# A change to a kernel

A Trainium2 kernel in raw Bass. Each change is traced through the code before it is run; then its result is given, and at the end why.

## The kernel

This version passes the check below. Parts that the changes do not touch are left out, as marked.

~~~python
import concourse.bass as bass
from concourse import mybir
from contextlib import ExitStack
def vit_block_kernel(
    nc: bass.Bass,
    patches: bass.AP,
    tok_w: bass.AP,
    wq: bass.AP,
    wk: bass.AP,
    wv: bass.AP,
    wo: bass.AP,
    bo: bass.AP,
# ... lines 13 to 19 left out
):
# ... lines 21 to 28 left out
    P = 128
    TT, _, DC, _ = patches.shape
    TOK = TT * P
    H = tok_w.shape[1]
    HC = H // P
    INNER = wq.shape[1]
    DH = 64
    HEADS = INNER // DH
    IC = INNER // P
    SEQ = 16
    QUAD = 32
    NQ = P // QUAD
    E = gate_w.shape[1]
    TOPK = 2
    FC = ffn // P
    F = ffn
    EW = expert_w.shape[2]
    O_W1, O_W2, O_WG = 0, HC * F, 2 * HC * F
    O_B1 = O_WG + FC * F
    O_B2 = O_B1 + FC
    O_W3 = O_B2 + FC
    O_BG = O_W3 + FC * H
    OVER = (TOK * TOPK - 1) // P
    BLOCKS = E + OVER
    ITERS = BLOCKS + 1
    EXTRA = ITERS + 2 - E
    SCALE = 1.0 / ((1.0 / H ** 0.5) * (DC * P) ** 0.5)
    EPS = 1e-5
    BETA = 1.0 / DH ** 0.5
    MASKED = -3.0e38
    CONSTS = 21
    ctx = ExitStack()
    with ctx:
        def sb(name, shape, dt=f32):
            return ctx.enter_context(nc.sbuf_tensor(name, shape, dt))
        def sem(name):
            return ctx.enter_context(nc.semaphore(name))
# ... lines 66 to 74 stand in the diff
        ew = sb("ew", [P, 2, EW])
        b3_sb = sb("b3_sb", [P, 2, H])
        hbuf = sb("hbuf", [P, TT, H])
        nrm = sb("nrm", [P, TT, H])
        stats = sb("stats", [P, TT, 6])
        mv = sb("mv", [P, TT, 2])
        lnv = sb("lnv", [P, TT])
        rough = sb("rough", [P, TT])
        newton = sb("newton", [P, TT, 2])
        rstd = sb("rstd", [P, TT])
        nT = sb("nT", [P, HC, TOK])
# ... lines 86 to 95 left out
        ixf = sb("ixf", [P, TOPK, TT])
        iotai = sb("iotai", [P, P], i32)
        iota = sb("iota", [P, P])
        prowi = sb("prowi", [P, 1], i32)
        prow = sb("prow", [P, 2])
        pick = sb("pick", [P, TOPK, TT, E])
# ... lines 102 to 113 left out
        pickslot = sb("pickslot", [P, TOPK, TT, E])
        slotf = sb("slotf", [P, TOPK, TT])
        sloti = sb("sloti", [P, TOPK, TT], u32)
        jle = sb("jle", [P, EXTRA, E])
        etab = sb("etab", [P, E + EXTRA])
        etabi = sb("etabi", [P, E + EXTRA], i32)
        nbf = sb("nbf", [P, 1])
        nbi = sb("nbi", [P, 1], i32)
        gdiff = sb("gdiff", [P, TT])
        gth = sb("gth", [P, TT])
        prob = sb("prob", [P, TOPK, TT])
        rank = sb("rank", [P, TT, E])
# ... lines 126 to 148 stand in the diff
        p_x1, p_x2, p_gat, p_g, p_y = psA[:, 0, :], psA[:, 1, :], psB[:, 0, :], psB[:, 1, :], psC[:, 0, 0:H]
        x_loaded = [sem(f"x_loaded{t}") for t in range(TT)]
        tw_loaded, wv_loaded, wq_loaded, wk_loaded, wo_loaded, small_loaded = (
            sem(n) for n in ("tw_loaded", "wv_loaded", "wq_loaded", "wk_loaded", "wo_loaded", "small_loaded"))
        w12_loaded, wg_loaded, w3_loaded = ([sem(f"{n}{i}") for i in range(2)] for n in ("w12_loaded", "wg_loaded", "w3_loaded"))
        const_ready = sem("const_ready")
        tok_done, h_ready, stats_done, var_ready, ln_ready, rough_ready, newton_ready, rstd_ready, nrm_ready, nTp_done, nT_ready = (
            sem(n) for n in ("tok_done", "h_ready", "stats_done", "var_ready", "ln_ready", "rough_ready", "newton_ready", "rstd_ready", "nrm_ready", "nTp_done", "nT_ready"))
        v_done, v_evac, q_done, q_evac, k_done, k_evac = (
            sem(n) for n in ("v_done", "v_evac", "q_done", "q_evac", "k_done", "k_evac"))
        sc_done, sc_evac, mx_ready, sub_ready, exp_ready, rs_ready, rr_ready, p_ready, pT_ready = (
            sem(n) for n in ("sc_done", "sc_evac", "mx_ready", "sub_ready", "exp_ready", "rs_ready", "rr_ready", "p_ready", "pT_ready"))
        pv_done, o_ready, oTp_done, oT_ready, wo_done, hb_ready = (
            sem(n) for n in ("pv_done", "o_ready", "oTp_done", "oT_ready", "wo_done", "hb_ready"))
        lg_done, lg_ready, m8_ready, ix_ready, pick_ready, both_ready, absent_ready, cum_done, route, table_ready, slots_ready = (
# ... lines 164 to 175 stand in the diff
        rel_renewed = sem("rel_renewed")
        mix_ready, out_ready, out_stored = sem("mix_ready"), sem("out_ready"), sem("out_stored")
        block = ctx.enter_context(nc.Block())
        def fixed(b):
            return isinstance(b, int)
        def at_least(engine, signal, count):
            if not fixed(count) or count >= 1:
                engine.wait_ge(signal, count)
        def guarded(engine, n_blocks, block_no, stage, *args):
            if fixed(block_no) and block_no < E:
                if block_no >= 0:
                    stage(block_no, *args)
            else:
                with engine.If(n_blocks > block_no):
                    stage(block_no, *args)
        @block.sync
        def _(sp):
            sp.dma_start(tw_sb[:], tok_w.rearrange("(c p) h -> p c h", p=P)).then_inc(tw_loaded, 16)
            for t in range(TT):
                sp.dma_start(x_sb[:, t], patches[t]).then_inc(x_loaded[t], 16)
            sp.dma_start(wv_sb[:], wv.rearrange("(c p) n -> p c n", p=P)).then_inc(wv_loaded, 16)
            sp.dma_start(wq_sb[:], wq.rearrange("(c p) n -> p c n", p=P)).then_inc(wq_loaded, 16)
            sp.dma_start(wk_sb[:], wk.rearrange("(c p) n -> p c n", p=P)).then_inc(wk_loaded, 16)
            sp.dma_start(wo_sb[:], wo.rearrange("(c p) n -> p c n", p=P)).then_inc(wo_loaded, 16)
            def expert(b):
                return b if fixed(b) else sp.value_load(etabi[0:1, bass.ds(b, 1)], min_val=0, max_val=E - 1)
            def load(e, par, lo, hi, signal):
                sp.dma_start(ew[:, par, lo:hi], expert_w[bass.ds(e, 1), :, lo:hi].rearrange("e p n -> (e p) n")
                             ).then_inc(signal[par], 16)
            def load_w12(b, par):
                load(expert(b), par, 0, O_WG, w12_loaded)
            def load_wg(b, par):
                load(expert(b), par, O_WG, O_W3, wg_loaded)
            def load_w3(b, par):
                e = expert(b)
                load(e, par, O_W3, EW, w3_loaded)
                sp.dma_start(b3_sb[:, par], b3[bass.ds(e, 1), :].rearrange("e h -> (e h)").partition_broadcast(P)
                             ).then_inc(w3_loaded[par], 16)
            for b in range(2):
                load_w12(b, b)
# ... lines 216 to 229 stand in the diff
                sp.wait_ge(y_ready, b + 1)
                sp.dma_start(slot_rows[bass.ds(b * P, P), :], ysb[:, par]).then_inc(y_stored[par], 16)
            sp.wait_ge(rows_zeroed, 16)
            def turn(k, par, n_blocks=None):
                guarded(sp, n_blocks, k + 2, next_w12, par)
                if not fixed(k) or k >= 1:
                    guarded(sp, n_blocks, k + 1, next_wg, 1 - par)
                guarded(sp, n_blocks, k - 2, store_y, par)
                if not fixed(k) or k >= 2:
                    guarded(sp, n_blocks, k, next_w3, par)
            for k in range(4):
                turn(k, k % 2)
            sp.wait_ge(table_ready, 1)
            n_blocks = sp.value_load(nbi[0:1, 0:1], min_val=E, max_val=BLOCKS)
            with sp.Fori(2, ITERS // 2) as i:
                for par in range(2):
                    turn(2 * i + par, par, n_blocks)
            guarded(sp, n_blocks, BLOCKS - 1, store_y, (BLOCKS - 1) % 2)
            for t in range(TT):
                sp.wait_ge(out_ready, t + 1)
                sp.dma_start(out[t * P:(t + 1) * P, :], hbuf[:, t]).then_inc(out_stored, 16)
            sp.wait_ge(out_stored, 16 * TT)
        @block.gpsimd
        def _(pool):
# ... lines 254 to 258 left out
            nc.gpsimd.iota(iotai[:], pattern=[[1, P]], base=0, channel_multiplier=0).then_inc(const_ready, 1)
            nc.gpsimd.iota(prowi[:], pattern=[[0, 1]], base=0, channel_multiplier=1).then_inc(const_ready, 1)
# ... lines 261 to 270 left out
                pool.wait_ge(const_ready, 11 + q)
                nc.gpsimd.affine_select(out=m, in_=m, compare_op=ALU.is_ge, fill=MASKED, base=0,
                                        pattern=[[-1, QUAD]], channel_multiplier=1).then_inc(const_ready, 1)
            for q in range(NQ):
                m = mask[q * QUAD:(q + 1) * QUAD, 0:SEQ]
                pool.wait_ge(const_ready, 15 + q)
                nc.gpsimd.affine_select(out=m, in_=m, compare_op=ALU.is_gt, fill=MASKED, base=SEQ,
                                        pattern=[[0, SEQ]], channel_multiplier=-1).then_inc(const_ready, 1)
            pool.wait_ge(const_ready, 19)
# ... lines 280 to 300 stand in the diff
                guarded(pool, n_blocks, b, stored)
            pool.wait_ge(slots_ready, 1)
            for t in range(TT):
                for k in range(TOPK):
                    nc.gpsimd.indirect_dma_start(
                        out=ysel[:, k, t, :], out_offset=None, in_=slot_rows,
                        in_offset=bass.IndirectOffsetOnAxis(ap=sloti[:, k, t:t + 1], axis=0),
                        bounds_check=BLOCKS * P - 1, oob_is_err=True).then_inc(ysel_loaded[t], 16)
        @block.scalar
        def _(act):
# ... lines 311 to 314 left out
            act.dma_start(slot_rows[E * P:BLOCKS * P, :].rearrange("(b p) h -> p b h", p=P),
                          zrow[:].rearrange("p (a h) -> p a h", a=1).broadcast_to([P, OVER, H])).then_inc(rows_zeroed, 16)
            def deviation(n):
                t = n % TT
                act.wait_ge(var_ready, n + 1)
                nc.scalar.activation(lnv[:, t:t + 1], mv[:, t, 1:2], ACT.Ln, bias=eps_c[:]).then_inc(ln_ready, 1)
                act.wait_ge(ln_ready, n + 1)
                nc.scalar.activation(rough[:, t:t + 1], lnv[:, t:t + 1], ACT.Exp, scale=-0.5).then_inc(rough_ready, 1)
            def transposed_out(n, bank):
                act.wait_ge(nTp_done, n + 1)
                t = n % TT
                nc.scalar.activation(nT[:, :, t * P:(t + 1) * P], bank[:, t % 2, 0:HC * P].rearrange("p (c n) -> p c n", c=HC),
                                     ACT.Copy).then_inc(nT_ready, 1)
            for t in range(TT):
                act.wait_ge(tok_done, t + 1)
                nc.scalar.activation(hbuf[:, t], psA[:, t % 2, 0:H], ACT.Copy, scale=SCALE).then_inc(h_ready, 1)
                deviation(t)
            for t in range(TT):
                transposed_out(t, psB)
            for c in range(IC):
                act.wait_ge(q_done, c + 1)
                nc.scalar.activation(qT[:, c], psC[:, 2 * (c % 2), :], ACT.Copy, scale=BETA).then_inc(q_evac, 1)
            def exponentials(t):
                act.wait_ge(sub_ready, t + 1)
                nc.scalar.activation(sc[:, t % 2], sc[:, t % 2], ACT.Exp).then_inc(exp_ready, 1)
            def heads_out(t):
                act.wait_ge(pv_done, t + 1)
# ... lines 342 to 383 stand in the diff
            transposed_out(TT + 1, psA)
            transposed_out(TT + 2, psA)
            deviation(TT + 3)
# ... lines 387 to 395 stand in the diff
                at_least(act, z_ready, b)
# ... lines 397 to 431 stand in the diff
            with act.Fori(2, ITERS // 2) as i:
                for par in range(2):
                    turn(2 * i + par, par, n_blocks)
        @block.vector
        def _(dve):
            def layer_norm(n, source_ready, source_count):
                t = n % TT
                dve.wait_ge(source_ready, source_count)
                nc.vector.bn_stats(stats[:, t], hbuf[:, t]).then_inc(stats_done, 1)
                dve.wait_ge(stats_done, n + 1)
                nc.vector.bn_aggr(mv[:, t], stats[:, t]).then_inc(var_ready, 1)
            def layer_norm_end(n):
# ... lines 444 to 455 left out
                nc.vector.tensor_scalar(nrm[:, t], hbuf[:, t], mv[:, t, 0:1], rstd[:, t:t + 1], ALU.subtract, ALU.mult
                                        ).then_inc(nrm_ready, 1)
            def values_out(t):
                dve.wait_ge(v_done, t + 1)
                nc.vector.tensor_copy(v_sb[:, t], psC[:, 2 * (t % 2):2 * (t % 2) + 2, :].rearrange("p a n -> p (a n)")
# ... lines 461 to 470 left out
            nc.vector.tensor_scalar(sbase[:], iota[:, 0:E], float(P), None, ALU.mult).then_inc(route, 1)
            for c in range(IC):
                dve.wait_ge(k_done, c + 1)
                nc.vector.tensor_copy(kT[:, c], psC[:, 2 * (c % 2) + 1, :]).then_inc(k_evac, 1)
            def scores_out(t):
                b = t % 2
                dve.wait_ge(sc_done, t + 1)
                if t >= 2:
                    dve.wait_ge(pT_ready, t - 1)
                nc.vector.tensor_tensor(sc[:, b].rearrange("p (u c) k -> p u c k", u=2),
                                        psA[:, :, 0:IC * QUAD].rearrange("p u (c k) -> p u c k", c=IC),
                                        mask[:].rearrange("p (a b k) -> p a b k", a=1, b=1).broadcast_to([P, 2, IC, QUAD]),
# ... lines 483 to 486 left out
                nc.vector.tensor_tensor(sc[:, b], sc[:, b], mx[:, b].rearrange("p (h a) -> p h a", a=1).broadcast_to([P, HEADS, QUAD]),
                                        ALU.subtract).then_inc(sub_ready, 1)
            def probabilities(t):
# ... lines 490 to 498 left out
                if t >= 2:
                    dve.wait_ge(pv_done, t - 1)
                nc.vector.transpose(pT[:, b].rearrange("p h k -> p (h k)"), sc[:, b].rearrange("p h k -> p (h k)")
                                    ).then_inc(pT_ready, 1)
            def heads_transposed(t):
                dve.wait_ge(oTp_done, t + 1)
                nc.vector.tensor_copy(oT[:, :, t * P:(t + 1) * P].rearrange("p (a c) n -> p a c n", a=2),
                                      psB[:].rearrange("p a (c n) -> p a c n", n=P)).then_inc(oT_ready, 1)
            def hidden_out(t):
                dve.wait_ge(wo_done, t + 1)
                if t == 0:
# ... lines 510 to 532 stand in the diff
                dve.wait_ge(nh_ready, t + 1)
                nc.vector.tensor_tensor(nrm_parts[:, 1, t], nrm[:, t], nrm_parts[:, 0, t].bitcast(f32), ALU.subtract
                                        ).then_inc(nl_ready, 1)
            scores_out(0)
            values_out(2)
            probabilities(0)
# ... lines 539 to 549 stand in the diff
            scores_out(3)
            heads_transposed(1)
            probabilities(3)
            hidden_out(1)
            heads_transposed(2)
            layer_norm_end(TT + 1)
            norm_parts(1)
            hidden_out(2)
# ... lines 558 to 565 stand in the diff
                nc.vector.tensor_tensor(lg[:, t0:t1], psB[:, bank, 0:n * E].rearrange("p (t e) -> p t e", t=n),
                                        gb_sb[:].rearrange("p (a e) -> p a e", a=1).broadcast_to([P, n, E]), ALU.add
                                        ).then_inc(lg_ready, n)
                dve.wait_ge(lg_ready, t1)
                for t in range(t0, t1):
                    nc.vector.max(m8[:, t], lg[:, t]).then_inc(m8_ready, 1)
                for t in range(t0, t1):
                    dve.wait_ge(m8_ready, t + 1)
                    nc.vector.max_index(ix8[:, t], m8[:, t], lg[:, t]).then_inc(ix_ready, 1)
                dve.wait_ge(ix_ready, t1)
                nc.vector.tensor_copy(ixf[:, :, t0:t1], ix8[:, t0:t1, 0:TOPK].rearrange("p t k -> p k t")).then_inc(ixf_ready, n)
                dve.wait_ge(ixf_ready, t1)
                for k in range(TOPK):
                    nc.vector.tensor_tensor(pick[:, k, t0:t1], iota[:, 0:E].rearrange("p (a e) -> p a e", a=1).broadcast_to([P, n, E]),
                                            ixf[:, k, t0:t1].rearrange("p (t a) -> p t a", a=1).broadcast_to([P, n, E]),
                                            ALU.is_equal).then_inc(pick_ready, n)
                dve.wait_ge(pick_ready, TOPK * t1)
                nc.vector.tensor_tensor(both[:, t0:t1], pick[:, 0, t0:t1], pick[:, 1, t0:t1], ALU.add).then_inc(both_ready, n)
                dve.wait_ge(both_ready, t1)
                nc.vector.tensor_scalar(absent[:, t0:t1], both[:, t0:t1], -float(2 * TOK), float(2 * TOK), ALU.mult, ALU.add
# ... lines 586 to 598 left out
                return tile.rearrange("p (a e) -> p a e", a=1).broadcast_to([P, TT, E])
            def of_token(slots):
                for k in range(TOPK):
                    nc.vector.tensor_tensor(pickslot[:, k], pick[:, k], slots, ALU.mult).then_inc(route, 1)
                    chain[0] += 1
                dve.wait_ge(route, chain[0])
            dve.wait_ge(cum_done, 1)
            dve.wait_ge(absent_ready, TT)
# ... lines 607 to 647 stand in the diff
                if not fixed(b) or b >= 2:
# ... lines 649 to 661 stand in the diff
            step(nc.vector.tensor_copy(pos[:, TT], psC[:, 2, TT * E:(TT + 1) * E]))
            count = pos[:, TT]
            step(nc.vector.tensor_scalar(wk8[:, 0], count, float(P), None, ALU.is_gt))
            step(nc.vector.scalar_tensor_tensor(wk8[:, 1], count, float(2 * P), wk8[:, 0], ALU.is_gt, ALU.add))
            step(nc.vector.scalar_tensor_tensor(wk8[:, 2], count, float(3 * P), wk8[:, 1], ALU.is_gt, ALU.add))
            step(nc.vector.tensor_tensor_scan(cum[:], wk8[:, 2], zero8[:], 0.0, ALU.add, ALU.add))
            step(nc.vector.tensor_scalar(nbf[:], cum[:, E - 1:E], float(E), None, ALU.add))
            nc.vector.tensor_copy(nbi[:], nbf[:]).then_inc(route, 1)
            chain[0] += 1
            nc.vector.tensor_copy(etab[:, 0:E], iota[:, 0:E]).then_inc(route, 1)
            chain[0] += 1
            step(nc.vector.tensor_tensor(jle[:], cum[:].rearrange("p (a e) -> p a e", a=1).broadcast_to([P, EXTRA, E]),
                                         iota[:, 0:EXTRA].rearrange("p (j a) -> p j a", a=1).broadcast_to([P, EXTRA, E]), ALU.is_le))
# ... lines 675 to 677 left out
            step(nc.vector.tensor_tensor(obase[:], cum[:], wk8[:, 2], ALU.subtract))
            step(nc.vector.tensor_scalar(obase[:], obase[:], float(P), float((E - 1) * P), ALU.mult, ALU.add))
            step(nc.vector.tensor_tensor(obase[:], obase[:], sbase[:], ALU.subtract))
            step(nc.vector.tensor_scalar(over8[:], cumulated, float(P), None, ALU.is_ge))
            step(nc.vector.tensor_tensor(over8[:], over8[:], over_experts(obase[:]), ALU.mult))
            step(nc.vector.tensor_tensor(pos[:, 0:TT], cumulated, over_experts(sbase[:]), ALU.add))
            step(nc.vector.tensor_tensor(slot8[:], pos[:, 0:TT], over8[:], ALU.add))
            of_token(slot8[:])
            step(nc.vector.tensor_reduce(slotf[:], pickslot[:], AX.X, ALU.add))
# ... lines 687 to 696 stand in the diff
                    turn(2 * i + par, par, build_onehot, n_blocks)
            nc.vector.tensor_scalar(rel[:], slotf[:], -float(E * P), None, ALU.add).then_inc(rel_ready, 1)
# ... lines 699 to 705 stand in the diff
            nc.vector.tensor_scalar(prob[:, 1], gth[:], -0.5, 0.5, ALU.mult, ALU.add).then_inc(prob_step, 1)
            dve.wait_ge(prob_step, 3)
            for t in range(TT):
                dve.wait_ge(ysel_loaded[t], 16 * TOPK)
                nc.vector.scalar_tensor_tensor(hbuf[:, t], ysel[:, 0, t], prob[:, 0, t:t + 1], hbuf[:, t], ALU.mult, ALU.add
                                               ).then_inc(mix_ready, 1)
                dve.wait_ge(mix_ready, t + 1)
                nc.vector.scalar_tensor_tensor(hbuf[:, t], ysel[:, 1, t], prob[:, 1, t:t + 1], hbuf[:, t], ALU.mult, ALU.add
                                               ).then_inc(out_ready, 1)
        @block.tensor
        def _(pe):
            mm = nc.tensor.matmul
            pe.wait_ge(tw_loaded, 16)
            for t in range(TT):
# ... lines 720 to 722 left out
                for c in range(DC):
                    last = mm(psA[:, t % 2, 0:H], x_sb[:, t, c], tw_sb[:, c], start=(c == 0), stop=(c == DC - 1))
                last.then_inc(tok_done, 1)
            pe.wait_ge(const_ready, CONSTS)
            def transposes(n, bank):
# ... lines 728 to 731 left out
                for c in range(HC):
                    last = nc.tensor.transpose(bank[:, t % 2, c * P:(c + 1) * P], nrm[:, t, c * P:(c + 1) * P], ident[:])
                last.then_inc(nTp_done, 1)
            def values(t):
                pe.wait_ge(nT_ready, t + 1)
                if t >= 2:
                    pe.wait_ge(q_evac, IC - 3 + t)
                    pe.wait_ge(k_evac, IC - 3 + t)
                for a in range(2):
                    for c in range(HC):
                        last = mm(psC[:, 2 * (t % 2) + a, :], nT[:, c, t * P:(t + 1) * P],
                                  wv_sb[:, c, a * 512:(a + 1) * 512], start=(c == 0), stop=(c == HC - 1))
                last.then_inc(v_done, 1)
# ... lines 745 to 752 left out
            def project(c, w, bank, done, evacuated):
# ... lines 754 to 757 left out
                for a in range(HC):
                    last = mm(psC[:, bank, :], w[:, a, c * P:(c + 1) * P], nT[:, a, :], start=(a == 0), stop=(a == HC - 1))
                last.then_inc(done, 1)
            pe.wait_ge(wq_loaded, 16)
            pe.wait_ge(wk_loaded, 16)
            for c in range(IC):
                project(c, wq_sb, 2 * (c % 2), q_done, q_evac)
                project(c, wk_sb, 2 * (c % 2) + 1, k_done, k_evac)
            def scores(t):
                if t == 0:
                    pe.wait_ge(q_evac, IC)
                    pe.wait_ge(k_evac, IC)
                else:
                    pe.wait_ge(sc_evac, t)
                for c in range(IC):
                    for j in range(NQ):
                        tok = slice(t * P + j * QUAD, t * P + (j + 1) * QUAD)
                        for u in range(2):
                            last = mm(psA[j * QUAD:(j + 1) * QUAD, u, c * QUAD:(c + 1) * QUAD],
                                      qT[u * DH:(u + 1) * DH, c, tok], kT[u * DH:(u + 1) * DH, c, tok], start=True, stop=True)
                last.then_inc(sc_done, 1)
            def weigh_values(t):
# ... lines 780 to 784 left out
                for j in range(NQ):
                    quad = slice(j * QUAD, (j + 1) * QUAD)
                    for h in range(HEADS):
                        last = mm(psC[quad, 2 + h // IC, (h % IC) * DH:(h % IC + 1) * DH],
                                  pT[quad, t % 2, (h % 2) * IC + h // 2, :], v_sb[quad, t, h * DH:(h + 1) * DH],
                                  start=True, stop=True)
                last.then_inc(pv_done, 1)
            def transpose_heads(t):
# ... lines 793 to 795 left out
                for c in range(IC):
                    last = nc.tensor.transpose(psB[:, c // 4, (c % 4) * P:(c % 4 + 1) * P], o_tok[:, t % 2, c * P:(c + 1) * P], ident[:])
                last.then_inc(oTp_done, 1)
            def project_out(t):
# ... lines 800 to 802 left out
                for c in range(IC):
                    last = mm(psC[:, t % 2, 0:H], oT[:, c, t * P:(t + 1) * P], wo_sb[:, c], start=(c == 0), stop=(c == IC - 1))
                last.then_inc(wo_done, 1)
            def logits(t0, t1, bank):
                pe.wait_ge(nT_ready, TT + t1)
                for t in range(t0, t1):
                    for c in range(HC):
                        last = mm(psB[:, bank, (t - t0) * E:(t - t0 + 1) * E], nT[:, c, t * P:(t + 1) * P], gw_sb[:, c],
                                  start=(c == 0), stop=(c == HC - 1))
                last.then_inc(lg_done, 1)
# ... lines 813 to 834 left out
            project_out(3)
            transposes(TT + 2, psA)
            logits(0, TT - 1, 0)
            transposes(TT + 3, psA)
            logits(TT - 1, TT, 1)
            for t in range(TT + 1):
                pe.wait_ge(both_ready, min(t + 1, TT))
                for a in range(min(t + 1, TT)):
# ... lines 843 to 899 stand in the diff
            n_blocks = pe.value_load(nbi[0:1, 0:1], min_val=E, max_val=BLOCKS)
            with pe.Fori(2, ITERS // 2) as i:
                for par in range(2):
                    turn(2 * i + par, par, n_blocks)
            guarded(pe, n_blocks, BLOCKS - 1, down, (BLOCKS - 1) % 2)
def kernel(**inputs):
    import numpy as _np
    import concourse.bacc as _bacc
    from concourse import mybir as _mybir
    from concourse.bass_utils import run_bass_kernel_spmd as _run
    P, PATCH = 128, 16
# ... lines 911 to 934 left out
    for name, a in laid.items():
        a = _np.ascontiguousarray(a)
        arrays[f"in_{name}"] = a
        args.append(nc.dram_tensor(f"in_{name}", a.shape, _mybir.dt.from_np(a.dtype), kind="ExternalInput").ap())
    blocks = e + (2 * tokens - 1) // P
    args.append(nc.dram_tensor("slot_rows", (blocks * P, h), _mybir.dt.float32, kind="Internal").ap())
    args.append(nc.dram_tensor("out_0", (tokens, h), _mybir.dt.float32, kind="ExternalOutput").ap())
# ... lines 942 to 944 left out
~~~

## The check

Each version is built for the chip and then run in the instruction-level simulator with its race detector on. The run must end, and the outputs must be finite and agree with the reference within bounds. A version can fail by a data race, a semaphore race, a deadlock, NaN or inf, wrong values, a read of memory that it has not written, or a refusal by the build. The simulator fills memory that was never written with NaN and refuses most reads of bytes that still belong to an earlier tile.

## Change 1, to the kernel above

~~~diff
--- before.py
+++ after.py
@@ -66,9 +66,19 @@
         early = sb("early", [P, DC * (TOK + H)])
         x_sb = early[:, 0:DC * TOK].rearrange("p (t c n) -> p t c n", t=TT, c=DC)
         tw_sb = early[:, DC * TOK:DC * (TOK + H)].rearrange("p (c h) -> p c h", c=DC)
-        x2s, z, s = (early[:, a * F:(a + 1) * F].rearrange("p (c n) -> p c n", c=FC) for a in range(3))
+        x2s = early[:, 0:F].rearrange("p (c n) -> p c n", c=FC)
+        zT, sT = (early[:, a * F:(a + 2) * F].rearrange("p (b c n) -> p b c n", b=2, c=FC) for a in (1, 3))
         o_tok = early[:, 0:2 * INNER].rearrange("p (a n) -> p a n", a=2)
-        ysb = early[:, 3 * F:3 * F + 2 * H].rearrange("p (a h) -> p a h", a=2)
+        ysb = early[:, 5 * F:5 * F + 2 * H].rearrange("p (a h) -> p a h", a=2)
+        wq_sb = sb("wq_sb", [P, HC, INNER])
+        wk_sb = sb("wk_sb", [P, HC, INNER])
+        wv_sb = sb("wv_sb", [P, HC, INNER])
+        wo_sb = sb("wo_sb", [P, IC, H])
+        qT = sb("qT", [P, IC, TOK])
+        kT = sb("kT", [P, IC, TOK])
+        v_sb = sb("v_sb", [P, TT, INNER])
+        oT = sb("oT", [P, IC, TOK])
+        ysel = qT[:, 0:TOPK * TT * H // TOK, :].rearrange("p a n -> p (a n)").rearrange("p (k t h) -> p k t h", k=TOPK, t=TT)
         bo_sb = sb("bo_sb", [P, H])
         gw_sb = sb("gw_sb", [P, HC, E])
         gb_sb = sb("gb_sb", [P, E])
@@ -126,23 +136,10 @@
         rank_b = sb("rank_b", [P, 2, TT])
         nrm_parts = sb("nrm_parts", [P, 2, TT, H], f32r)
         rel = sb("rel", [P, TOPK, TT])
-        onehot = sb("onehot", [P, 2, TT, P], f32r)
+        onehot = sb("onehot", [P, TT, 2 * P], f32r)
         eps_c = sb("eps_c", [P, 1])
         zrow = sb("zrow", [P, H])
-        xT = sb("xT", [P, 2, 2, HC, P], f32r)
-        zT = sb("zT", [P, 2, 2, FC, P], f32r)
-        W = HC * INNER
-        with nc.sbuf_tensor("attention", [P, 12, W], f32) as attention:
-            (wq_sb, wk_sb, wv_sb), wo_sb = ([attention[:, a].rearrange("p (c n) -> p c n", c=HC) for a in range(3)],
-                                            attention[:, 3].rearrange("p (c n) -> p c n", c=IC))
-            qT, kT, oT = (attention[:, a:a + 2].rearrange("p a (c n) -> p (a c) n", n=TOK) for a in (4, 6, 10))
-            v_sb = attention[:, 8:10].rearrange("p a (t n) -> p (a t) n", n=INNER)
-        parts = sb("parts", [P, 11, W], f32r)
-        ysel = sb("ysel", [P, TOPK, TT, H])
-        sT = parts[:, 3, 0:4 * F].rearrange("p (b a c n) -> p b a c n", b=2, a=2, c=FC)
-        w12_parts = [(parts[:, 0, 0:2 * HC * F], parts[:, 1, 0:2 * HC * F]), (parts[:, 6, 0:2 * HC * F], parts[:, 7, 0:2 * HC * F])]
-        wg_parts = [(parts[:, 2, 0:FC * F], parts[:, 4, 0:FC * F]), (parts[:, 8, 0:FC * F], parts[:, 9, 0:FC * F])]
-        w3_parts = [(parts[:, a, 0:FC * H], parts[:, a, FC * H:2 * FC * H]) for a in (5, 10)]
+        xT = sb("xT", [P, HC, 2 * P])
         psA = ctx.enter_context(nc.psum_tensor("psA", [P, 2, 512], f32))
         psB = ctx.enter_context(nc.psum_tensor("psB", [P, 2, 512], f32))
         psC = ctx.enter_context(nc.psum_tensor("psC", [P, 4, 512], f32))
@@ -164,12 +161,10 @@
             sem(n) for n in ("lg_done", "lg_ready", "m8_ready", "ix_ready", "pick_ready", "both_ready", "absent_ready", "cum_done", "route", "table_ready", "slots_ready"))
         prob_step, gth_ready = sem("prob_step"), sem("gth_ready")
         h1_ready, ixf_ready = sem("h1_ready"), sem("ixf_ready")
-        rel_ready, hot_part, hot_ready, gat_done, xT_ready, up_done, x2_ready, z_ready, zh_ready, zl_ready = (
-            sem(n) for n in ("rel_ready", "hot_part", "hot_ready", "gat_done", "xT_ready", "up_done", "x2_ready", "z_ready", "zh_ready", "zl_ready"))
-        g_done, s_ready, sh_ready, sl_ready, y_done, y_ready, rank_ready, nh_ready, nl_ready = (
-            sem(n) for n in ("g_done", "s_ready", "sh_ready", "sl_ready", "y_done", "y_ready", "rank_ready", "nh_ready", "nl_ready"))
-        w12h_ready, w12l_ready, wgh_ready, wgl_ready, w3h_ready, w3l_ready = (
-            sem(n) for n in ("w12h_ready", "w12l_ready", "wgh_ready", "wgl_ready", "w3h_ready", "w3l_ready"))
+        rel_ready, hot_part, hot_ready, gat_done, xT_ready, up_done, x2_ready, z_ready = (
+            sem(n) for n in ("rel_ready", "hot_part", "hot_ready", "gat_done", "xT_ready", "up_done", "x2_ready", "z_ready"))
+        g_done, s_ready, y_done, y_ready, rank_ready, nh_ready, nl_ready = (
+            sem(n) for n in ("g_done", "s_ready", "y_done", "y_ready", "rank_ready", "nh_ready", "nl_ready"))
         y_stored = [sem(f"y_stored{i}") for i in range(2)]
         ysel_loaded = [sem(f"ysel_loaded{i}") for i in range(TT)]
         rows_zeroed = sem("rows_zeroed")
@@ -216,14 +211,12 @@
                 load_wg(b, b)
                 load_w3(b, b)
             def next_w12(b, par):
-                sp.wait_ge(w12l_ready, 2 * b - 2)
+                sp.wait_ge(up_done, b - 1)
                 load_w12(b, par)
             def next_wg(b, par):
-                sp.wait_ge(wgl_ready, b - 1)
-                sp.wait_ge(z_ready, b - 1)
+                sp.wait_ge(g_done, b - 1)
                 load_wg(b, par)
             def next_w3(b, par):
-                sp.wait_ge(w3l_ready, b - 1)
                 sp.wait_ge(y_ready, b - 1)
                 load_w3(b, par)
             def store_y(b, par):
@@ -280,21 +273,8 @@
             nc.gpsimd.tensor_copy(iota[:], iotai[:]).then_inc(const_ready, 1)
             pool.wait_ge(const_ready, 20)
             nc.gpsimd.tensor_copy(prow[:, 0:1], prowi[:]).then_inc(const_ready, 1)
-            def wg_low(b, par):
-                pool.wait_ge(wgh_ready, b + 1)
-                if fixed(b) and b < 2:
-                    pool.wait_ge(*((sc_done, TT) if b == 0 else (pv_done, TT)))
-                else:
-                    pool.wait_ge(g_done, b - 1)
-                nc.gpsimd.tensor_tensor(wg_parts[par][1], ew[:, par, O_WG:O_B1], wg_parts[par][0].bitcast(f32), ALU.subtract
-                                        ).then_inc(wgl_ready, 1)
-            for b in range(4):
-                wg_low(b, b % 2)
             pool.wait_ge(table_ready, 1)
             n_blocks = pool.value_load(nbi[0:1, 0:1], min_val=E, max_val=BLOCKS)
-            with pool.Fori(2, ITERS // 2) as i:
-                for par in range(2):
-                    guarded(pool, n_blocks, 2 * i + par, wg_low, par)
             def stored(b):
                 pool.wait_ge(y_stored[b % 2], 16 * (b // 2 + 1))
             for b in range(E - 2, BLOCKS):
@@ -342,42 +322,15 @@
                 if t >= 2:
                     act.wait_ge(oTp_done, t - 1)
                 nc.scalar.activation(o_tok[:, t % 2].rearrange("p (a n) -> p a n", a=2), psC[:, 2:4, :], ACT.Copy).then_inc(o_ready, 1)
-            def w12_high(b, par, half):
-                act.wait_ge(w12_loaded[par], 8 * (b - par) + 16)
-                if fixed(b) and b < 2:
-                    act.wait_ge(*((q_done, IC) if b == 0 else (sc_done, TT)))
-                else:
-                    act.wait_ge(up_done, b - 1)
-                at = slice(half * HC * F, (half + 1) * HC * F)
-                nc.scalar.activation(w12_parts[par][0][:, at], ew[:, par, at], ACT.Copy).then_inc(w12h_ready, 1)
-            def wg_high(b, par):
-                act.wait_ge(wg_loaded[par], 8 * (b - par) + 16)
-                if fixed(b) and b < 2:
-                    act.wait_ge(*((v_done, TT) if b == 0 else (pv_done, TT)))
-                else:
-                    act.wait_ge(g_done, b - 1)
-                nc.scalar.activation(wg_parts[par][0], ew[:, par, O_WG:O_B1], ACT.Copy).then_inc(wgh_ready, 1)
-            def w3_high(b, par):
-                act.wait_ge(w3_loaded[par], 16 * (b - par) + 32)
-                if fixed(b) and b < 2:
-                    act.wait_ge(*((sc_done, TT) if b == 0 else (wo_done, TT)))
-                else:
-                    act.wait_ge(y_done, b - 1)
-                nc.scalar.activation(w3_parts[par][0], ew[:, par, O_W3:O_BG], ACT.Copy).then_inc(w3h_ready, 1)
-            w12_high(0, 0, 0)
-            w12_high(0, 0, 1)
             exponentials(0)
             exponentials(1)
             heads_out(0)
-            wg_high(0, 0)
             exponentials(2)
             heads_out(1)
             deviation(TT)
             exponentials(3)
             heads_out(2)
             deviation(TT + 1)
-            w12_high(1, 1, 0)
-            w12_high(1, 1, 1)
             heads_out(3)
             deviation(TT + 2)
             transposed_out(TT, psA)
@@ -387,9 +340,9 @@
             transposed_out(TT + 3, psA)
             act.wait_ge(prob_step, 1)
             nc.scalar.activation(gth[:], gdiff[:], ACT.Tanh, scale=0.5).then_inc(gth_ready, 1)
-            def x_out(b, par):
-                act.wait_ge(gat_done, b + 1)
-                nc.scalar.activation(xT[:, par].rearrange("p a c n -> p (a c n)"), p_gat, ACT.Copy).then_inc(xT_ready, 1)
+            def x_out(b):
+                act.wait_ge(gat_done, b // 2 + 1)
+                nc.scalar.activation(xT[:].rearrange("p c n -> p (c n)"), p_gat, ACT.Copy).then_inc(xT_ready, 1)
             def x2_out(b, par):
                 act.wait_ge(up_done, b + 1)
                 act.wait_ge(wg_loaded[par], 8 * (b - par) + 16)
@@ -397,35 +350,20 @@
                 for c in range(FC):
                     nc.scalar.activation(x2s[:, c], p_x2[:, c * P:(c + 1) * P], ACT.Identity, bias=ew[:, par, O_B2 + c:O_B2 + c + 1]
                                          ).then_inc(x2_ready, 1)
-            def z_high(b, par):
-                act.wait_ge(z_ready, b + 1)
-                at_least(act, g_done, b - 1)
-                nc.scalar.activation(zT[:, par, 0], z, ACT.Copy).then_inc(zh_ready, 1)
             def silu(b, par):
                 act.wait_ge(g_done, b + 1)
                 act.wait_ge(w3_loaded[par], 16 * (b - par) + 32)
-                at_least(act, sl_ready, b)
+                at_least(act, y_done, b - 1)
                 for c in range(FC):
-                    nc.scalar.activation(s[:, c], p_g[:, c * P:(c + 1) * P], ACT.Silu, bias=ew[:, par, O_BG + c:O_BG + c + 1]
+                    nc.scalar.activation(sT[:, par, c], p_g[:, c * P:(c + 1) * P], ACT.Silu, bias=ew[:, par, O_BG + c:O_BG + c + 1]
                                          ).then_inc(s_ready, 1)
-                act.wait_ge(s_ready, FC * (b + 1))
-                at_least(act, y_done, b - 1)
-                nc.scalar.activation(sT[:, par, 0], s, ACT.Copy).then_inc(sh_ready, 1)
             def turn(k, par, n_blocks=None):
-                guarded(act, n_blocks, k + 1, w12_high, 1 - par, 0)
                 guarded(act, n_blocks, k, x2_out, par)
-                guarded(act, n_blocks, k + 1, x_out, 1 - par)
-                guarded(act, n_blocks, k + 1, w12_high, 1 - par, 1)
-                guarded(act, n_blocks, k, z_high, par)
-                if not fixed(k) or k >= 1:
-                    guarded(act, n_blocks, k, wg_high, par)
+                if par == 1:
+                    guarded(act, n_blocks, k + 1, x_out)
                 guarded(act, n_blocks, k - 1, silu, 1 - par)
-                guarded(act, n_blocks, k - 1, w3_high, 1 - par)
-            x_out(0, 0)
-            x2_out(0, 0)
-            x_out(1, 1)
-            z_high(0, 0)
-            for k in range(1, 4):
+            x_out(0)
+            for k in range(4):
                 turn(k, k % 2)
             act.wait_ge(table_ready, 1)
             n_blocks = act.value_load(nbi[0:1, 0:1], min_val=E, max_val=BLOCKS)
@@ -510,23 +448,6 @@
                     dve.wait_ge(hb_ready, TT)
                 nc.vector.tensor_tensor(hbuf[:, t], psC[:, t % 2, 0:H], hbuf[:, t], ALU.add).then_inc(h1_ready, 1)
                 layer_norm(TT + t, h1_ready, t + 1)
-            def w12_low(b, par, half):
-                dve.wait_ge(w12h_ready, 2 * b + half + 1)
-                if fixed(b) and b < 2:
-                    dve.wait_ge(*((k_done, IC) if b == 0 else (sc_done, TT)))
-                else:
-                    dve.wait_ge(up_done, b - 1)
-                at = slice(half * HC * F, (half + 1) * HC * F)
-                nc.vector.tensor_tensor(w12_parts[par][1][:, at], ew[:, par, at], w12_parts[par][0][:, at].bitcast(f32), ALU.subtract
-                                        ).then_inc(w12l_ready, 1)
-            def w3_low(b, par):
-                dve.wait_ge(w3h_ready, b + 1)
-                if fixed(b) and b < 2:
-                    dve.wait_ge(*((sc_done, TT) if b == 0 else (wo_done, TT)))
-                else:
-                    dve.wait_ge(y_done, b - 1)
-                nc.vector.tensor_tensor(w3_parts[par][1], ew[:, par, O_W3:O_BG], w3_parts[par][0].bitcast(f32), ALU.subtract
-                                        ).then_inc(w3l_ready, 1)
             def norm_parts(t):
                 dve.wait_ge(nrm_ready, TT + t + 1)
                 nc.vector.tensor_copy(nrm_parts[:, 0, t], nrm[:, t]).then_inc(nh_ready, 1)
@@ -539,11 +460,9 @@
             scores_out(1)
             values_out(3)
             probabilities(1)
-            w12_low(0, 0, 0)
             scores_out(2)
             heads_transposed(0)
             probabilities(2)
-            w12_low(0, 0, 1)
             hidden_out(0)
             layer_norm_end(TT)
             norm_parts(0)
@@ -558,8 +477,6 @@
             heads_transposed(3)
             layer_norm_end(TT + 2)
             norm_parts(2)
-            w12_low(1, 1, 0)
-            w12_low(1, 1, 1)
             def choose(t0, t1, bank, done):
                 n = t1 - t0
                 dve.wait_ge(lg_done, done)
@@ -607,41 +524,32 @@
             nc.vector.tensor_tensor(rank[:], cumulated, absent[:], ALU.add).then_inc(rank_ready, 1)
             def build_onehot(b, par):
                 dve.wait_ge(rank_ready, 1)
-                at_least(dve, gat_done, b - 1)
+                at_least(dve, gat_done, b // 2)
                 nc.vector.tensor_copy(rank_b[:, par], rank[:, :, bass.ds(b, 1)].rearrange("p t a -> p (t a)")).then_inc(rel_ready, 1)
                 dve.wait_ge(rel_ready, b + 1)
                 for t in range(TT):
-                    nc.vector.tensor_scalar(onehot[:, par, t], iota[:], rank_b[:, par, t:t + 1], None, ALU.is_equal
+                    nc.vector.tensor_scalar(onehot[:, t, par * P:(par + 1) * P], iota[:], rank_b[:, par, t:t + 1], None, ALU.is_equal
                                             ).then_inc(hot_ready, 1)
             def build_over_onehot(b, par):
                 dve.wait_ge(rel_ready, b + 1)
-                dve.wait_ge(gat_done, b - 1)
+                dve.wait_ge(gat_done, b // 2)
                 for t in range(TT):
-                    nc.vector.tensor_scalar(onehot[:, par, t], iota[:], rel[:, 0, t:t + 1], None, ALU.is_equal
+                    nc.vector.tensor_scalar(onehot[:, t, par * P:(par + 1) * P], iota[:], rel[:, 0, t:t + 1], None, ALU.is_equal
                                             ).then_inc(hot_part, 1)
                 for t in range(TT):
                     dve.wait_ge(hot_part, TT * (b - E) + t + 1)
-                    nc.vector.scalar_tensor_tensor(onehot[:, par, t], iota[:], rel[:, 1, t:t + 1], onehot[:, par, t].bitcast(f32),
+                    nc.vector.scalar_tensor_tensor(onehot[:, t, par * P:(par + 1) * P], iota[:], rel[:, 1, t:t + 1], onehot[:, t, par * P:(par + 1) * P].bitcast(f32),
                                                    ALU.is_equal, ALU.add).then_inc(hot_ready, 1)
                 dve.wait_ge(hot_ready, TT * (b + 1))
                 nc.vector.tensor_scalar(rel[:], rel[:], -float(P), None, ALU.add).then_inc(rel_ready, 1)
             def gated(b, par):
                 dve.wait_ge(up_done, b + 1)
-                at_least(dve, zh_ready, b)
-                at_least(dve, zl_ready, b)
+                at_least(dve, g_done, b - 1)
                 for c in range(FC):
                     dve.wait_ge(x2_ready, FC * b + c + 1)
-                    multiplied = nc.vector.scalar_tensor_tensor(z[:, c], p_x1[:, c * P:(c + 1) * P], ew[:, par, O_B1 + c:O_B1 + c + 1],
+                    multiplied = nc.vector.scalar_tensor_tensor(zT[:, par, c], p_x1[:, c * P:(c + 1) * P], ew[:, par, O_B1 + c:O_B1 + c + 1],
                                                                 x2s[:, c], ALU.add, ALU.mult)
                 multiplied.then_inc(z_ready, 1)
-            def z_low(b, par):
-                dve.wait_ge(zh_ready, b + 1)
-                at_least(dve, g_done, b - 1)
-                nc.vector.tensor_tensor(zT[:, par, 1], z, zT[:, par, 0].bitcast(f32), ALU.subtract).then_inc(zl_ready, 1)
-            def s_low(b, par):
-                dve.wait_ge(sh_ready, b + 1)
-                at_least(dve, y_done, b - 1)
-                nc.vector.tensor_tensor(sT[:, par, 1], s, sT[:, par, 0].bitcast(f32), ALU.subtract).then_inc(sl_ready, 1)
             def y_out(b, par):
                 dve.wait_ge(y_done, b + 1)
                 dve.wait_ge(w3_loaded[par], 16 * (b - par) + 32)
@@ -649,13 +557,10 @@
                     dve.wait_ge(y_stored[par], 8 * (b - par))
                 nc.vector.tensor_tensor(ysb[:, par], p_y, b3_sb[:, par], ALU.add).then_inc(y_ready, 1)
             def turn(k, par, onehots, n_blocks=None):
-                guarded(dve, n_blocks, k - 2, s_low, par)
-                guarded(dve, n_blocks, k + 2, onehots, par)
-                guarded(dve, n_blocks, k + 1, w12_low, 1 - par, 0)
                 guarded(dve, n_blocks, k, gated, par)
-                guarded(dve, n_blocks, k + 1, w12_low, 1 - par, 1)
-                guarded(dve, n_blocks, k, z_low, par)
-                guarded(dve, n_blocks, k - 1, w3_low, 1 - par)
+                if par == 1:
+                    for u in range(2):
+                        guarded(dve, n_blocks, k + 1, lambda b: onehots(b + u, u))
                 guarded(dve, n_blocks, k - 2, y_out, par)
             build_onehot(0, 0)
             build_onehot(1, 1)
@@ -687,10 +592,7 @@
             nc.vector.tensor_copy(sloti[:], slotf[:]).then_inc(slots_ready, 1)
             nc.vector.tensor_tensor(gdiff[:], m8[:, :, 0], m8[:, :, 1], ALU.subtract).then_inc(prob_step, 1)
             n_blocks = dve.value_load(nbi[0:1, 0:1], min_val=E, max_val=BLOCKS)
-            build_onehot(2, 0)
-            gated(0, 0)
-            z_low(0, 0)
-            for k in range(1, 4):
+            for k in range(4):
                 turn(k, k % 2, build_onehot)
             with dve.Fori(2, E // 2 - 1) as i:
                 for par in range(2):
@@ -699,7 +601,6 @@
             with dve.Fori(E // 2 - 1, ITERS // 2) as i:
                 for par in range(2):
                     turn(2 * i + par, par, build_over_onehot, n_blocks)
-            guarded(dve, n_blocks, BLOCKS - 1, s_low, (BLOCKS - 1) % 2)
             guarded(dve, n_blocks, BLOCKS - 1, y_out, (BLOCKS - 1) % 2)
             dve.wait_ge(gth_ready, 1)
             nc.vector.tensor_scalar(prob[:, 0], gth[:], 0.5, 0.5, ALU.mult, ALU.add).then_inc(prob_step, 1)
@@ -843,57 +744,51 @@
                     last = mm(psC[:, 2, t * E:(t + 1) * E], tri[:] if a == t else ones[:], both[:, a],
                               start=(a == 0), stop=(a == min(t, TT - 1)))
             last.then_inc(cum_done, 1)
-            PARTS = ((0, 0), (1, 0), (0, 1))
-            def gather(b, par):
-                pe.wait_ge(hot_ready, TT * (b + 1))
+            def gather(b):
+                pe.wait_ge(hot_ready, TT * (b + 2))
                 if fixed(b) and b == 0:
                     pe.wait_ge(nl_ready, TT)
-                at_least(pe, xT_ready, b)
-                for part in range(2):
-                    for c in range(HC):
-                        at = (part * HC + c) * P
+                at_least(pe, xT_ready, b // 2)
+                for c in range(HC):
+                    for part in range(2):
                         for t in range(TT):
-                            last = mm(p_gat[:, at:at + P], nrm_parts[:, part, t, c * P:(c + 1) * P], onehot[:, par, t],
-                                      start=(t == 0), stop=(t == TT - 1))
+                            last = mm(p_gat[:, c * 2 * P:(c + 1) * 2 * P], nrm_parts[:, part, t, c * P:(c + 1) * P], onehot[:, t],
+                                      start=(part == 0 and t == 0), stop=(part == 1 and t == TT - 1))
                 last.then_inc(gat_done, 1)
             def up(b, par):
-                pe.wait_ge(xT_ready, b + 1)
-                pe.wait_ge(w12l_ready, 2 * b + 2)
+                pe.wait_ge(xT_ready, (b - par) // 2 + 1)
+                pe.wait_ge(w12_loaded[par], 8 * (b - par) + 16)
                 at_least(pe, z_ready, b)
                 for bank, matrix in ((p_x2, O_W2), (p_x1, O_W1)):
                     for f in range(FC):
-                        for n, (w, x) in enumerate(PARTS):
-                            for c in range(HC):
-                                at = matrix + c * F + f * P
-                                last = mm(bank[:, f * P:(f + 1) * P], w12_parts[par][w][:, at:at + P], xT[:, par, x, c],
-                                          start=(n == 0 and c == 0), stop=(n == 2 and c == HC - 1))
+                        for c in range(HC):
+                            at = matrix + c * F + f * P
+                            last = mm(bank[:, f * P:(f + 1) * P], ew[:, par, at:at + P], xT[:, c, par * P:(par + 1) * P],
+                                      start=(c == 0), stop=(c == HC - 1))
                 last.then_inc(up_done, 1)
             def gate(b, par):
-                pe.wait_ge(zl_ready, b + 1)
-                pe.wait_ge(wgl_ready, b + 1)
+                pe.wait_ge(z_ready, b + 1)
+                pe.wait_ge(wg_loaded[par], 8 * (b - par) + 16)
                 at_least(pe, s_ready, FC * b)
                 for g in range(FC):
-                    for n, (w, x) in enumerate(PARTS):
-                        for c in range(FC):
-                            at = c * F + g * P
-                            last = mm(p_g[:, g * P:(g + 1) * P], wg_parts[par][w][:, at:at + P], zT[:, par, x, c],
-                                      start=(n == 0 and c == 0), stop=(n == 2 and c == FC - 1))
+                    for c in range(FC):
+                        at = O_WG + c * F + g * P
+                        last = mm(p_g[:, g * P:(g + 1) * P], ew[:, par, at:at + P], zT[:, par, c], start=(c == 0), stop=(c == FC - 1))
                 last.then_inc(g_done, 1)
             def down(b, par):
-                pe.wait_ge(sl_ready, b + 1)
-                pe.wait_ge(w3l_ready, b + 1)
+                pe.wait_ge(s_ready, FC * (b + 1))
+                pe.wait_ge(w3_loaded[par], 16 * (b - par) + 32)
                 at_least(pe, y_ready, b)
-                for n, (w, x) in enumerate(PARTS):
-                    for c in range(FC):
-                        last = mm(p_y, sT[:, par, x, c], w3_parts[par][w][:, c * H:(c + 1) * H],
-                                  start=(n == 0 and c == 0), stop=(n == 2 and c == FC - 1))
+                for c in range(FC):
+                    last = mm(p_y, sT[:, par, c], ew[:, par, O_W3 + c * H:O_W3 + (c + 1) * H], start=(c == 0), stop=(c == FC - 1))
                 last.then_inc(y_done, 1)
             def turn(k, par, n_blocks=None):
                 guarded(pe, n_blocks, k, up, par)
-                guarded(pe, n_blocks, k + 1, gather, 1 - par)
+                guarded(pe, n_blocks, k - 2, down, par)
+                if par == 1:
+                    guarded(pe, n_blocks, k + 1, gather)
                 guarded(pe, n_blocks, k - 1, gate, 1 - par)
-                guarded(pe, n_blocks, k - 2, down, par)
-            gather(0, 0)
+            gather(0)
             for k in range(4):
                 turn(k, k % 2)
             pe.wait_ge(table_ready, 1)
~~~

### Trace

1. Hunks in order.
 - Buffers: `early` is recut into `x2s`, two-deep `zT` and `sT`, and `ysb` at `5 * F`. Attention tensors get separate allocations, and `ysel` becomes a view of `qT`. `onehot` becomes `[P, TT, 2 * P]` and `xT` `[P, HC, 2 * P]` in f32. `attention`, `parts` and the weight splits go.
 - Semaphores: the high/low ones of the weights, `z` and `s` go.
 - SP: `next_w12`, `next_wg` and `next_w3` wait on `up_done`, `g_done` and `y_ready`.
 - Pool: the `wg_low` loop goes.
 - ACT: splits go; `x_out` runs per pair; `silu` writes `sT`.
 - DVE: splits go; `gated` writes `zT`; onehots are built in pairs.
 - PE: `gather` per pair; `up`, `gate`, `down` in fp32 straight from `ew`.

2. Sizes. `kT[:, c]` takes a whole 512-wide bank, so TOK=512 and TT=4. `o_ready` copies `psC[:, 2:4, :]`, so INNER=1024 and IC=8. The old gather filled `p_gat` with 2·HC·128 columns, which gives HC=2 and H=256. The old `parts` slices bound F at 512. E is read as 8 from names such as `zero8`; then OVER=7, BLOCKS=15, ITERS=16.
 Does `ysb` end inside `early`? At F=512 it ends at 2560+512=3072. `early` has DC·768. The patch width is in left-out lines; with PATCH 16 and three channels DC=6, giving 4608. It fits on that reading.

3. Space. The old `attention` slab was 12·8 KiB = 96 KiB, reused by `parts` and `ysel`. The new tensors are 24+8+16+16+16+16 = 96 KiB. `zT` as its own buffer is gone and `xT` shrinks. There is no growth.

4. Aliases. `ysel` takes `qT[:, 0:4, :]`, 2·4·256/512 = 4 rows, 2048 floats, contiguous. Could a gather DMA overwrite `qT` while scores still read it? Pool issues after `pool.wait_ge(slots_ready, 1)`. DVE reaches that after `dve.wait_ge(cum_done, 1)`, and PE signals `cum_done` after all scores. Closed.
 `x2s`, `zT` and part of `sT` lie over `o_tok`. The first write follows `up_done` or `g_done`, which PE raises long after the head transposes. `ysb` lies over `x_sb`, read only by the token matmuls. Closed.

5. Operands. `up` multiplies `ew[:, par, at:at + P]` by `xT[:, c, par * P:(par + 1) * P]`, both f32; `gate` and `down` also use f32 pairs. `gather` uses f32r on both sides. Its output is 256 columns at c·256, so 0..255 and 256..511 of psB bank 0: one bank. The Trainium skill's PSUM page says a first matmul clears the has-written bits of the whole bank. Does group c=1 spoil c=0? Group c=0 has finished all eight matmuls by then, with its stop at part 1, t=3, and data is not cleared. The groups of `up` and `gate` are likewise sequential. Closed.
 `x_out` copies 512 columns in order (c, par, n), the layout `up` indexes.

6. Pair building, first trips. `build_onehot(0, 0)` and `(1, 1)` bring `hot_ready` to 8; `gather(0)` waits TT·2=8 and `nl_ready` 4. `x_out(0)` waits `gat_done` 1 and gives `xT_ready` 1. `up(0)` and `up(1)` both need (b-par)//2+1 = 1.
 DVE k=1 builds 2 and 3, each after `gat_done` 1. `gather(2)` waits `hot_ready` 16 and `xT_ready` 1. k=3 builds 4, 5 after `gat_done` 2; the dynamic trip k=5 builds 6, 7 after 3.
 Does 7 precede the over blocks? The first `Fori` runs only i=2, and k=7 in the second builds 8, 9. `rel_ready` is 8, then the initial `rel` write makes 9; block 8 waits 9 and raises 10; block 9 waits 10. `hot_part` waits are 1..4, then 5..8. Consistent.

7. Odd block count. If n_blocks is 9, does `gather(8)` wait for a missing block 9? Its wait is TT·10=40. Both lambdas are guarded by the same `k + 1`, so `onehots(b + u, u)` runs for 8 and 9. Closed. At k=13 blocks 14 and 15 are built; 15 is never used by `up`. At k=15 the guard n_blocks > 16 is false everywhere.

8. Overwrites of `xT` and `onehot`. Can `x_out(2)` overwrite `xT` while `up(1)` reads it? ACT's preceding `x2_out(1)` waits `up_done` 2, and `gat_done` 2 follows `up(1)` on PE, whose matmuls complete in program order as the skill's TensorE page states. Both halves are free. `onehot` for pair 2, 3 is rewritten only after gather 0 completed. Closed. `rank_b[:, par]` is protected by the same wait.

9. Weight reloads. Old waits on the low parts are replaced.
 - `next_w12(2)` waits `up_done` 1, and `up(0)` is the only reader of 0..O_WG.
 - `next_wg(2)` waits `g_done` 1. The dropped `z_ready` wait covered the DVE read of `O_B1`; `gate(0)` itself waited `z_ready` 1, which follows `x2_ready` and the ACT read of `O_B2`. Covered.
 - `next_w3(2)` waits `y_ready` 1, after `down(0)`, which followed `silu(0)`, the reader of `O_BG`; `y_out(0)` reads `b3_sb` itself.
 The consumers' load counts: `w12_loaded[0]` is 32 at b=2 and `w3_loaded[0]` 64, matching one 16 per block and two 16s per block. Each refill follows all consumers' waits, so increments of two blocks never mix.

10. `zT`, `sT` and banks. `gated(2)` rewrites `zT[0]` after `g_done` 1; `silu(2)` rewrites `sT[0]` after `y_done` 1. `x2s` is single; the next `x2_out` has `at_least(act, z_ready, b)`. `up(b)` waits `z_ready` b, so both psA banks are drained. `gate(b)` waits `s_ready` 4b for psB bank 1; `down(b)` waits `y_ready` b. Does PE read every `sT` chunk after its write? `down` waits FC·(b+1) with each chunk counted. `zT` counts only its last chunk; VectorE is strict FIFO by the skill's PSUM page, and its next operation starts after the flush. Closed.

11. Deadlock, trip k=3. PE: `up(3)`, `down(1)`, `gather(4)`, `gate(2)`. `up(3)` needs `z_ready` 3 and w12 of block 3, loaded in SP turn 1. `down(1)` needs `s_ready` 8 from ACT turn 2 and `y_ready` 1 from DVE turn 2. `gather(4)` needs DVE's onehots after `gated(3)`, which needs only `up(3)` and `x2_out(3)`. The wg of block 3 loads in SP turn 2 after `gate(1)`. ACT then does `x_out(4)`, and `silu(2)` after `gate(2)`. No cycle; SP's `store_y(1)` waits on DVE turn 3, which nothing earlier blocks.
 Last trip: k=15 runs `gate(14)` and `silu(14)` when n_blocks is 15; the tail runs `down(14)`, `y_out(14)`, `store_y(14)`. Pool's removed loop fed only `wgl_ready`, which has no remaining waiter.

12. New arithmetic on loop values, `b // 2` and `(b - par) // 2`, appears in waits inside `Fori`; no printed line shows it refused, so no fault rests on it. Numerically, fp32 products replace three split products, and the gather sums high and low parts in one group, so values should stay close.

13. Forecast: no fault was found. The riskiest new access is the pair-wide `xT` overwrite, closed by `act.wait_ge(gat_done, b // 2 + 1)` behind `up` on PE. What remains is the left-out DC and the division on register expressions. A pass is expected.

Verdict before the run: it passes the check (chance of passing: 86 in 100).

### Result

The version passed the check.

## Why change 1 passed

A near version deadlocked:

~~~text
DeadlockException: Deadlock detected!
simulate(): machine quiescent with 6 timeline(s) still parked — deadlock:
  Core 0: DVE waits for PE, PE waits for DVE.
  The program has branches, so an instruction said to be still to come may never run.
  Core 0: DVE is stuck at I-1063 (EventSemaphore, just before kernel.py:549): g_done (Sem172) is 0 and must be >= 1. PE I-2250 (Matmult, kernel.py:775) would add 1, but comes 33 instructions after I-2216, where PE is stuck; 4 more instructions would add to it.
[cut]
~~~

From that version to this one (the hunks that bear on the fault; 2 others are left out):

~~~diff
--- before.py
+++ after.py
@@ -67,7 +67,8 @@
         x_sb = early[:, 0:DC * TOK].rearrange("p (t c n) -> p t c n", t=TT, c=DC)
         tw_sb = early[:, DC * TOK:DC * (TOK + H)].rearrange("p (c h) -> p c h", c=DC)
-        x2s, zT, sT = (early[:, a * F:(a + 1) * F].rearrange("p (c n) -> p c n", c=FC) for a in range(3))
+        x2s = early[:, 0:F].rearrange("p (c n) -> p c n", c=FC)
+        zT, sT = (early[:, a * F:(a + 2) * F].rearrange("p (b c n) -> p b c n", b=2, c=FC) for a in (1, 3))
         o_tok = early[:, 0:2 * INNER].rearrange("p (a n) -> p a n", a=2)
-        ysb = early[:, 3 * F:3 * F + 2 * H].rearrange("p (a h) -> p a h", a=2)
+        ysb = early[:, 5 * F:5 * F + 2 * H].rearrange("p (a h) -> p a h", a=2)
         wq_sb = sb("wq_sb", [P, HC, INNER])
         wk_sb = sb("wk_sb", [P, HC, INNER])
@@ -544,8 +545,8 @@
             def gated(b, par):
                 dve.wait_ge(up_done, b + 1)
-                at_least(dve, g_done, b)
+                at_least(dve, g_done, b - 1)
                 for c in range(FC):
                     dve.wait_ge(x2_ready, FC * b + c + 1)
-                    multiplied = nc.vector.scalar_tensor_tensor(zT[:, c], p_x1[:, c * P:(c + 1) * P], ew[:, par, O_B1 + c:O_B1 + c + 1],
+                    multiplied = nc.vector.scalar_tensor_tensor(zT[:, par, c], p_x1[:, c * P:(c + 1) * P], ew[:, par, O_B1 + c:O_B1 + c + 1],
                                                                 x2s[:, c], ALU.add, ALU.mult)
                 multiplied.then_inc(z_ready, 1)
@@ -773,5 +774,5 @@
                     for c in range(FC):
                         at = O_WG + c * F + g * P
-                        last = mm(p_g[:, g * P:(g + 1) * P], ew[:, par, at:at + P], zT[:, c], start=(c == 0), stop=(c == FC - 1))
+                        last = mm(p_g[:, g * P:(g + 1) * P], ew[:, par, at:at + P], zT[:, par, c], start=(c == 0), stop=(c == FC - 1))
                 last.then_inc(g_done, 1)
             def down(b, par):
~~~

The easiest place to break was PE's order in turn 1: `gather` of block 2 comes before `gate` of block 0. That gather waits `hot_ready` 16, and DVE builds onehots 2 and 3 only after `gated(1, 1)` in its own turn.

In the near version `at_least(dve, g_done, b)` made `gated(1, 1)` wait for `g_done` 1, which only `gate(0, 0)` supplies, behind the gather. The message has DVE at `g_done` 0, needing 1, and PE parked before its increment; PE's parked instruction is likely gather 2's wait on `hot_ready`.

Here `at_least(dve, g_done, b - 1)` drops the wait at block 1. At block 3 it asks for `g_done` 2, which `gate(1, 1)` gives in PE turn 2, before `gather(4)` in turn 3. The looser count is sound because `zT[:, par, c]` has two halves: block b rewrites the half that `gate` of b-2 read, and `g_done` b-1 means that gate has finished.

The deciding rule, from the code and the message: a wait in DVE's queue ahead of the onehots must not need a PE increment queued behind the gather that needs those onehots.

The trace in hindsight. The forecast was right. Step 11 decided it, with one false reason: "gated(3), which needs only up(3) and x2_out(3)". It also waits `g_done` 2, met by `gate(1)` in PE turn 2. That count is where the near version failed, at block 1, and step 13 named the `xT` overwrite as riskiest instead.

Step 10's "its next operation starts after the flush" is too flat: the skill's Vector page says an op that is not held starts earlier; the simulator pass settles nothing there for the chip.

The DC=6 and E=8 readings were guesses over left-out lines. The pass settles the doubt over divided loop values in waits: the build accepted them.

To carry over. When work is batched per pair ahead of a later stage on one queue, list every wait before the batch's producer, with its count at the first odd block, and check that none needs an increment queued behind the batch's consumer.
